# A change to a kernel

A Trainium2 kernel in raw Bass. Each change is traced through the code before it is run; then its result is given, and at the end why.

## The inputs

The reference program's inputs, by name, type and shape:

~~~text
x: float32 [8, 256, 1024]
ctx_4096: float32 [8, 256, 1024]
L0_xattn_Wq: float32 [1024, 1024]
L0_xattn_bq: float32 [1024]
L0_xattn_Wk: float32 [1024, 1024]
L0_xattn_bk: float32 [1024]
L0_ffn_qweight: int32 [128, 1024]
L0_ffn_qzeros: int32 [8, 128]
L0_ffn_scales: float32 [8, 1024]
L0_ffn_bias: float32 [1024]
L0_ffn_g_idx: int32 [1024]
~~~

## The kernel

This version passes the check below. Parts that the changes do not touch are left out, as marked.

~~~python
from contextlib import ExitStack
import concourse.bass as bass
from concourse import mybir
ALU = mybir.AluOpType
ACT = mybir.ActivationFunctionType
AX_X = mybir.AxisListType.X
F32 = mybir.dt.float32
F32R = mybir.dt.float32r
BF16 = mybir.dt.bfloat16
I32 = mybir.dt.int32
P = 128
HALF = 512
EPS = 1e-5
NIB = 4
MASK = (1 << NIB) - 1
QUADRANTS = (0, 32, 64)
KB = 1024
LEFT = ("a11", "a12", "s2", "s1", "s3", "s4", "a22")
RIGHT = ("b11", "b21", "t2", "t1", "t3", "b22", "t4")
N_PROD = len(LEFT)
def wait(eng, sem, events):
    if events > 0:
        eng.wait_ge(sem, events)
class Order:
    def __init__(self, eng, sem):
        self.eng, self.sem, self.k = eng, sem, 0
    def link(self, ins):
        ins.then_inc(self.sem, 1)
        self.k += 1
        self.eng.wait_ge(self.sem, self.k)
def xattn_ffn_kernel(nc, x, ctx, Wq, bq, Wk, bk, qweight, qzeros, scales, bias, g_idx, out):
    B, S, D = x.shape
    G = scales.shape[0]
    assert ctx.shape == x.shape and S == 2 * P and D == 2 * HALF and bq.shape[0] == D
    NB = D // P
    QT = S // P
    PACK = 32 // NIB
    assert NB == PACK == B == 8 and qweight.shape[0] == P
    SCALE = 1.0 / float(D) ** 0.5
    PAIRS = B // 2
    KH = NB // 2
    x_rows = x.rearrange("b (t p) d -> b p t d", p=P)
    ctx_rows = ctx.rearrange("b (t p) d -> b p t d", p=P)
    out_rows = out.rearrange("b (t p) d -> b p t d", p=P)
# ... lines 45 to 53 stand in the diff
        BASE = 16512
        def at(name, kb, shape, dt):
            return nc.alloc_sbuf_tensor_at(name, shape, dt, offset=BASE + int(kb * KB)).ap()
# ... lines 57 to 60 left out
        pid = at("pid", 0.59375, [P, 1], F32)
        pidi = at("pidi", 0.625, [P, 1], I32)
        stats = at("stats", 0.65625, [P, QT, 2, 6], F32)
        mv = at("mv", 0.75, [P, QT, 2], F32)
        pairs = at("pairs", 0.78125, [P, 8, 2], F32)
        rstd, power, rmax, nmax, ebias, esum, rsum, ones2 = (pairs[:, i, :] for i in range(8))
# ... lines 67 to 73 stand in the diff
        DW = D + 2
        SEG = DW // 3
# ... lines 76 to 85 left out
        qz_n = at("qz_n", 30, [P, D], I32)
        qz = at("qz", 50, [P, P], I32)
        KT = QUADRANTS[-1] + G
        xT_hi = at("xT_hi", 66, [P, NB, 2 * S], F32R)
# ... lines 90 to 95 stand in the diff
        packed = at("packed", 182.25, [P, D], I32)
# ... lines 97 to 103 stand in the diff
        cT_hi = [at(f"cT_hi{i}", kb, [P, NB, S], F32R) for i, kb in enumerate((178.25, 66))]
        cT_lo = [at(f"cT_lo{i}", kb, [P, NB, S], F32R) for i, kb in enumerate((186.25, 74))]
        tT_hi = [at(f"tT_hi{i}", kb, [P, NB, S], F32R) for i, kb in enumerate((98.0625, 106.0625, 194.25))]
        tT_lo = [at(f"tT_lo{b}", slot[b], [P, NB, S], F32R) for b in range(B)]
        cin = [at(f"cin{i}", kb, [P, QT, D], F32) for i, kb in enumerate((162.25, 170.25, 58))]
        xres = [at(f"xres{b}", slot[b], [P, QT, D], F32) for b in range(B)]
# ... lines 110 to 121 stand in the diff
        l_sum = {n: at(f"l_sum_{n}", l_place[n] + 2, [P, HALF], F32) for n in ("s1", "s2", "s3", "s4")}
        a21 = at("a21", 204.25, [P, HALF], F32)
        yin = at("yin", 58, [P, QT, D], F32)
        bias_rows = at("bias_rows", 200.25, [P, D], F32)
        bank = [stack.enter_context(nc.psum_tensor(f"bank{i}", [P, HALF], F32)) for i in range(8)]
# ... lines 127 to 133 left out
        s_m, s_mhi, s_mlo = sem("proj_summed"), sem("proj_hi_done"), sem("proj_lo_done")
        s_wcol, s_uacc = sem("wcol_done"), sem("u_by_partition")
# ... lines 136 to 142 stand in the diff
        s_xtr, s_xhi, s_xlo = sem("xn_transposed"), sem("xT_hi_done"), sem("xT_lo_done")
        s_xused = sem("xT_tile_used")
        s_t, s_tev, s_tsh, s_tsl = sem("t_summed"), sem("t_evicted"), sem("t_split_hi"), sem("t_split_lo")
# ... lines 146 to 164 stand in the diff
        def pv_bank(b, g):
            return bank[5 + (4 * b + g) % 3]
# ... lines 167 to 170 left out
        def c_bank(b, u):
            return bank[(3 if b else 6) + u % 2]
        def y_bank(f, name):
            return bank[dict(a21=3, a22=4, a11=0, a12=3)[name] if f == 0 else dict(a21=4, a22=5, a11=6, a12=7)[name]]
        ORDER = (4, 5, 6, 7, 0, 1, 2, 3)
# ... lines 176 to 197 stand in the diff
            def load_wq(b):
                sp.dma_start(wq_stage[b % 2], wq_rows[:, :, b * P:(b + 1) * P]).then_inc(s_wql[b % 2], 16)
            def first_wq(h, done):
                cs = slice(KH * h, KH * (h + 1))
                sp.dma_start(wq_stage[0][:, cs, :], wq_rows[:, cs, 0:P]).then_inc(done, 16)
            first_wq(0, s_wq0)
            for h, done in enumerate((s_wk0, s_wkl[0])):
                cols = slice(h * HALF, (h + 1) * HALF)
                sp.dma_start(wk_stage[0][:, cols], wk_rows[:, 0, cols]).then_inc(done, 16)
# ... lines 207 to 222 left out
            sp.dma_start(packed, qweight).then_inc(s_pk, 16)
# ... lines 224 to 227 left out
                load_wq(b)
            def load_ctx(b):
# ... lines 230 to 235 stand in the diff
                    sp.wait_ge(s_cnlo, 4 * (b - 2))
                    sp.wait_ge(s_ctr, 4 * (b - 2))
                sp.dma_start(cin[b % 3], ctx_rows[b]).then_inc(s_cl[b % 3], 16)
            def load_x(b):
                sp.wait_ge(s_sc, NB * (b + 1))
                sp.dma_start(xres[b], x_rows[b]).then_inc(s_xrl[b % 2], 16)
# ... lines 242 to 275 stand in the diff
                if 0 < b <= KH:
                    store_x1(b - 1)
                if b == 1:
                    sp.dma_start(bias_rows, bias.rearrange("(o n) -> o n", o=1).broadcast_to([P, D])).then_inc(s_bias, 16)
# ... lines 280 to 288 stand in the diff
                    if f == B - 1 and t == 1:
                        sp.wait_ge(s_acc, N_PROD * f + 5)
                        sp.dma_start(rows[:, 1, HALF:D], x1_of(f)[:, 1, HALF:D]).then_inc(s_st[f % KH], 16)
                        sp.wait_ge(s_acc, N_PROD * f + 7)
                        sp.dma_start(rows[:, 1, 0:HALF], x1_of(f)[:, 1, 0:HALF]).then_inc(s_st[f % KH], 16)
                    else:
                        sp.wait_ge(s_acc, N_PROD * f + n + 1)
# ... lines 296 to 302 stand in the diff
        def _(pool):
            order = Order(pool, s_pool)
            order.link(pool.memset(ident, 0.0))
            pool.affine_select(out=ident, in_=ident, compare_op=ALU.not_equal, fill=1.0,
# ... lines 307 to 310 left out
            pool.memset(gid_i[0:KT, :], 0).then_inc(s_const, 1)
            pool.memset(sc_f[0:KT, :], 0.0).then_inc(s_const, 1)
            pool.memset(zz[0:KT, :], 0.0).then_inc(s_const, 1)
# ... lines 314 to 324 left out
            def rsqrt(n):
                pool.wait_ge(s_stat, n + 1)
                pool.tensor_tensor(rstd, mv[:, :, 1], power, ALU.pow).then_inc(s_rstd, 1)
# ... lines 328 to 330 left out
            def ctx_lo(b):
                for h in range(2 * QT):
                    kt, cols = h // 2, slice(h % 2 * HALF, (h % 2 + 1) * HALF)
# ... lines 334 to 357 stand in the diff
                    pool.wait_ge(s_lsum, 4 * f + L_SUM["s2" if name == "s1" else "s4"] + 1)
                pool.tensor_tensor(l_lo[name], l_sum[name], l_hi[name].bitcast(F32), ALU.subtract).then_inc(s_llo_p, 1)
            def add_bias(f):
                if f == 0:
                    pool.wait_ge(s_bias, 16)
                pool.wait_ge(s_yn, QT * (f + 1))
                for t in range(QT):
# ... lines 365 to 371 stand in the diff
            for f in range(B):
# ... lines 373 to 379 left out
        def _(act):
            def copy(out_, in_):
                return act.activation(out_, in_, ACT.Copy)
# ... lines 383 to 394 left out
            for h, loaded in enumerate((s_wk0, s_wkl[0])):
                cols = slice(h * HALF, (h + 1) * HALF)
# ... lines 397 to 415 left out
            for b in range(NB):
# ... lines 417 to 424 left out
                for n in range(3):
                    act.wait_ge(s_m, 3 * b + n + 1)
                    cols = slice(n * SEG, min((n + 1) * SEG, D))
                    copy(m_hi[:, b, cols], bank[3 * (b % 2) + n][:, 0:cols.stop - cols.start]).then_inc(s_mhi, 1)
            for u in range(4, NB):
                x_hi(0, u)
            for h in range(2):
                act.wait_ge(s_wr, h + 1)
                copy(wrow[:, h * HALF:(h + 1) * HALF], bank[4 + h][:, :]).then_inc(s_wrow, 1)
# ... lines 434 to 441 stand in the diff
                copy(cT_hi[b > 0][:, 2 * u:2 * u + 2, :], c_bank(b, u)[:, :].rearrange("p (k q) -> p k q", k=2)
                     ).then_inc(s_chi, 1)
# ... lines 444 to 451 stand in the diff
                else:
                    act.wait_ge(s_sc, NB * (b - 1))
                act.wait_ge(s_tev, NB * (b // 2 + 1))
                copy(tT_hi[b % 2 if b else 2][:, ks, :], t_pair[b // 2][:, b % 2, ks, :]).then_inc(s_tsh, 1)
            def ctx_hi(b):
# ... lines 457 to 459 left out
                else:
# ... lines 461 to 486 stand in the diff
            def p_hi(b):
# ... lines 488 to 503 stand in the diff
            def left_hi(b, name):
                n = LEFT.index(name)
                wait(act, s_ff, N_PROD * (b - 1) + n + 1)
                if name in l_sum:
                    act.wait_ge(s_lsum, 4 * b + L_SUM[name] + 1)
                    copy(l_hi[name], l_sum[name]).then_inc(s_lhi, 1)
# ... lines 510 to 516 stand in the diff
                    c_hi(b + 1, 0)
# ... lines 518 to 527 left out
                else:
                    a21_copy(0)
                    act.wait_ge(s_cnlo, 4 * (B - 1))
# ... lines 531 to 545 stand in the diff
            act.wait_ge(s_pv, 4 * B)
            left_hi(0, "a22")
# ... lines 548 to 552 left out
        def _(dve):
            order = Order(dve, s_dve)
            def low(out_, full, hi, done):
                return dve.tensor_tensor(out_, full, hi.bitcast(F32), ALU.subtract).then_inc(done, 1)
# ... lines 557 to 608 left out
            def x_stats(b):
                dve.wait_ge(s_xl[b % 2], 16 * (b // 2 + 1))
                ln_stats(xin[:, b % 2, :, :])
            def x_apply(b):
                ln_apply(xin[:, b % 2, :, :], b, s_xn)
            def x_lo(p, u):
                dve.wait_ge(s_xhi, NB * p + u + 1)
                low(xT_lo[:, u, :], bank[6 + u % 2][:, :], xT_hi[:, u, :], s_xlo)
            dve.wait_ge(s_const, 8)
            for b in range(NB):
# ... lines 619 to 632 left out
                for n in range(3):
                    dve.wait_ge(s_mhi, 3 * b + n + 1)
                    cols = slice(n * SEG, min((n + 1) * SEG, D))
# ... lines 636 to 646 left out
            def row_terms(b):
                if b == 0:
                    dve.wait_ge(s_wrow, 2)
                dve.wait_ge(s_xn, QT * (b + 1))
                for t in range(QT):
                    for h in range(2):
                        cols = slice(h * HALF, (h + 1) * HALF)
                        i = QT * b + t
                        order.link(dve.tensor_tensor_reduce(junk, xin[:, b % 2, t, cols], wrow[:, cols], 1.0, 0.0,
                                                            ALU.mult, ALU.add, cdot[:, h, i:i + 1]))
                cols = slice(QT * b, QT * (b + 1))
                order.link(dve.scalar_tensor_tensor(out=ccur[:, cols], in0=cdot[:, 0, cols], scalar=bsum[:, 1:2],
                                                    in1=cdot[:, 1, cols], op0=ALU.add, op1=ALU.add))
# ... lines 660 to 719 stand in the diff
            def invert_sum(b):
                dve.wait_ge(s_e, QT * (b + 1))
                wait(dve, s_x1, 4 * b)
                order.link(dve.reciprocal(rsum, esum))
            def residual(b, g):
                if g == 0:
                    dve.wait_ge(s_xrl[b % 2], 16 * (b // 2 + 1))
                q, cols = g // 2, slice(g % 2 * HALF, (g % 2 + 1) * HALF)
# ... lines 728 to 750 stand in the diff
                if name == "s1":
                    dve.wait_ge(s_a21, b + 1)
                    dve.wait_ge(s_ytr, 4 * b + 2)
                    ins = dve.tensor_tensor(l_sum["s1"], y_bank(b, "a22")[:, :], a21, ALU.add)
                elif name == "s2":
                    dve.wait_ge(s_lhi, N_PROD * b + L_HI["a11"] + 1)
                    dve.wait_ge(s_lsum, 4 * b + 1)
                    ins = dve.tensor_tensor(l_sum["s2"], l_sum["s1"], y_bank(b, "a11")[:, :], ALU.subtract)
                elif name == "s3":
                    ins = dve.tensor_tensor(l_sum["s3"], y_bank(b, "a11")[:, :], a21, ALU.subtract)
                else:
                    dve.wait_ge(s_lhi, N_PROD * b + L_HI["a12"] + 1)
                    dve.wait_ge(s_lsum, 4 * b + 2)
                    ins = dve.tensor_tensor(l_sum["s4"], y_bank(b, "a12")[:, :], l_sum["s2"], ALU.subtract)
                ins.then_inc(s_lsum, 1)
            def left_lo(b, name):
                dve.wait_ge(s_lhi, N_PROD * b + L_HI[name] + 1)
# ... lines 768 to 774 stand in the diff
                if f == 0:
                    dve.wait_ge(s_cnlo, 4 * (B - 2))
# ... lines 777 to 787 stand in the diff
                    p_lo(b - 1)
# ... lines 789 to 795 stand in the diff
                    c_lo(b + 1, 3)
                else:
                    left_sum(0, "s1")
# ... lines 799 to 825 stand in the diff
            left_sum(0, "s4")
            def added(f, n):
                dve.wait_ge(s_ff, N_PROD * f + n + 1)
# ... lines 829 to 831 left out
                if n in (1, 4, 5):
                    dve.wait_ge(s_acc, N_PROD * f + {1: 1, 4: 4, 5: 3}[n])
                part = x1_of(f)[:, t, h * HALF:(h + 1) * HALF]
                dve.tensor_tensor(part, part, prod_bank(f, n)[:, :], ALU.add).then_inc(s_acc, 1)
# ... lines 836 to 867 left out
        def _(pe):
# ... lines 869 to 889 left out
            for b in range(NB):
                for c in range(NB):
# ... lines 892 to 897 left out
                    for n in range(3):
                        cols = slice(n * SEG, (n + 1) * SEG)
# ... lines 900 to 916 left out
            def w_row():
                pe.wait_ge(s_wcol, NB)
                pe.wait_ge(s_mlo, 3 * NB)
                for n in range(NB):
                    ins = pe.matmul(bank[4 + n // 4][:, n % 4 * P:(n % 4 + 1) * P],
# ... lines 922 to 937 stand in the diff
                if b == 0:
                    pe.wait_ge(s_xlo, NB * PAIRS)
                    if u >= 2:
                        pe.wait_ge(s_clo, u - 1)
                else:
                    if b == 1 and u == 0:
                        pe.wait_ge(s_tev, NB * PAIRS)
                    wait(pe, s_clo, 4 * b + u - 1)
# ... lines 946 to 950 left out
            for p in range(PAIRS):
                for j in range(NB):
# ... lines 953 to 958 left out
                    for i in range(NB):
# ... lines 960 to 969 left out
                        for u in X_TR.get((p, j, i), ()):
                            x_tr(p + (j > 0), u)
# ... lines 972 to 979 stand in the diff
                pe.wait_ge(s_e, QT * (b + 1))
                wait(pe, s_plo, b)
# ... lines 982 to 986 left out
            def pv(b):
                pe.wait_ge(s_plo, b + 1)
                for g in range(4):
                    q, cols = g // 2, slice(g % 2 * HALF, (g % 2 + 1) * HALF)
                    wait(pe, s_x1, 4 * b + g - 2)
# ... lines 992 to 1044 left out
            def product(b, n):
# ... lines 1046 to 1054 left out
                elif n == 3:
                    wait(pe, s_acc, N_PROD * (b - 1) + 6)
                    if b == 0:
                        pe.wait_ge(s_lsum, 3)
                else:
                    pe.wait_ge(s_acc, N_PROD * b + {2: 1, 4: 3, 5: 4, 6: 5}[n])
# ... lines 1061 to 1064 left out
                    pe.wait_ge(s_llo_p, 4 * b + L_LO_P[name] + 1)
                fresh = n in (0, 1, 3)
# ... lines 1067 to 1080 stand in the diff
                    product(b, n)
                    if b == 0 and n == 1:
# ... lines 1083 to 1090 left out
def kernel(**inputs):
# ... lines 1092 to 1096 left out
    for name in _INS:
        a = np.ascontiguousarray(inputs[name])
        arrays[f"in_{name}"] = a
        args.append(nc.dram_tensor(f"in_{name}", a.shape, mybir.dt.from_np(a.dtype), kind="ExternalInput").ap())
# ... lines 1101 to 1103 left out
~~~

## The check

Each version is built for the chip and then run in the instruction-level simulator with its race detector on. The run must end, and the outputs must be finite and agree with the reference within bounds. A version can fail by a data race, a semaphore race, a deadlock, NaN or inf, wrong values, a read of memory that it has not written, or a refusal by the build. The simulator fills memory that was never written with NaN and refuses most reads of bytes that still belong to an earlier tile. The race detector takes semaphore waits and drains, with what follows from them, as order. Queue order serves between TensorE's matmuls and transposes, except in the row-tile case below; on another engine it does not order a compute instruction's write after an earlier compute instruction's read, whatever the distance. It also counts as data races, when nothing orders them, two engines on one PSUM bank and 32-partition quadrant, reads included; two matmuls from different row tiles of one tiling mode into one bank and quadrant; and two Pool instructions in which different Q7 cores both read or both write the same 16 partitions, the cores being counted from each operand's start partition. A wait on an engine's compute instruction covers its earlier compute instructions. Most reads of SBUF or PSUM bytes last written under another tensor's name are refused, padding included.

## Change 1, to the kernel above

~~~diff
--- before.py
+++ after.py
@@ -45,9 +45,7 @@
     wq_rows = Wq.rearrange("(p c) i -> p c i", c=NB)
     wk_rows = Wk.rearrange("(p c) j -> p c j", c=NB)
     x1_dram = nc.dram_tensor("x1_scratch", [KH, P, QT, D], F32).ap()
-    w_dram = nc.dram_tensor("w_scratch", [D, D], F32).ap()
-    w_by_nibble = w_dram.rearrange("(p t) o -> t p o", t=PACK)
-    w_by_tile = w_dram.rearrange("(t p) o -> t p o", p=P)
+    r_dram = nc.dram_tensor("right_scratch", [KH, P, 2 * N_PROD, HALF], F32).ap()
     with ExitStack() as stack:
         def sem(name):
             return stack.enter_context(nc.semaphore(name))
@@ -67,7 +65,7 @@
         cdot = at("cdot", 0.84375, [P, 2, 2 * B], F32)
         ccur = at("ccur", 0.96875, [P, 2 * B], F32)
         bcols = at("bcols", 1.03125, [P, 2, NB], F32)
-        onehot = at("onehot", 1.25, [P, P], BF16)
+        onehot = [at(f"onehot{i}", 1.25 + 0.25 * i, [P, P], BF16) for i in range(2)]
         jcol = at("jcol", 1.09375, [P, NB], F32)
         m_hi = at("m_hi", 2, [P, NB, D], F32R)
         m_lo = at("m_lo", 34, [P, NB, D], F32R)
@@ -90,6 +88,14 @@
         xT_lo = at("xT_lo", WKL, [P, NB, 2 * S], F32R)
         slot = [kb + 8 * i for kb in (130.25, 146.25, 82, 114.0625) for i in range(2)]
         t_pair = [at(f"t_pair{p}", slot[2 * p], [P, 2, NB, S], F32) for p in range(PAIRS)]
+        w_kb = [192.25, slot[6], slot[6], 192.25]
+        sum_kb = [slot[7], slot[7], slot[7], 170.25]
+        wt = [[at(f"wt{k}_{i}", w_kb[k] + 4 * i, [P, D], F32) for i in range(2)] for k in range(KH)]
+        part_kb = [dict(b11=w_kb[k], b12=w_kb[k] + 2, b21=w_kb[k] + 4, b22=w_kb[k] + 6, t1=sum_kb[k], t2=sum_kb[k] + 2,
+                        t3=sum_kb[k] + 4, t4=sum_kb[k] + 6) for k in range(KH)]
+        part = [{n: at(f"part{k}_{n}", kb, [P, HALF], F32) for n, kb in part_kb[k].items()} for k in range(KH)]
+        part_lo = [{n: at(f"part_lo{k}_{n}", part_kb[k][n], [P, HALF], F32R) for n in RIGHT} for k in range(KH)]
+        part_hi = [at(f"part_hi{i}", 202.25 + 2 * i, [P, HALF], F32R) for i in range(2)]
         xin = at("xin", 162.25, [P, 2, QT, D], F32)
         wrow = at("wrow", 178.25, [P, D], F32)
         uacc = wrow
@@ -97,7 +103,6 @@
         gid = at("gid", 186.25, [P, D], BF16)
         s3 = at("s3", 188.25, [P, D], BF16)
         zz = at("zz", 190.25, [P, D], BF16)
-        wt = [at(f"wt{i}", 192.25 + 4 * i, [P, D], F32) for i in range(2)]
         junk = at("junk", 200.25, [P, HALF], F32)
         cn_hi = at("cn_hi", 178.25, [P, QT, D], F32R)
         cn_lo = at("cn_lo", 186.25, [P, QT, D], F32R)
@@ -110,12 +115,13 @@
         prob = at("prob", 194.25, [P, QT, S], F32)
         pT_hi = at("pT_hi", 196.25, [P, QT, S], F32R)
         pT_lo = at("pT_lo", 198.25, [P, QT, S], F32R)
-        places = [[2 + 28 * k + 2 * i for i in range(14)] for k in range(2)]
-        places.append([slot[0] + 2 * i for i in range(14)])
-        places.append([slot[0] + 28, slot[0] + 30] + [66 + 2 * i for i in range(8)] + [106.0625 + 2 * i for i in range(4)])
-        r_hi = [[at(f"r_hi{k}_{n}", places[k][2 * n], [P, HALF], F32R) for n in range(N_PROD)] for k in range(KH)]
-        r_lo = [[at(f"r_lo{k}_{n}", places[k][2 * n + 1], [P, HALF], F32R) for n in range(N_PROD)] for k in range(KH)]
-        r_full = [[at(f"r_full{k}_{n}", places[k][2 * n + 1], [P, HALF], F32) for n in range(N_PROD)] for k in range(KH)]
+        r_tile = [at(f"r_tile{k}", kb, [P, 2 * N_PROD, HALF], F32R) for k, kb in enumerate((2, 30, slot[0]))]
+        r_last = [at(f"r_last{i}", kb, [P, m, HALF], F32R) for i, (kb, m) in enumerate(((slot[0] + 28, 2), (66, 8), (106.0625, 4)))]
+        def right(k, m):
+            if k < KH - 1:
+                return r_tile[k][:, m, :]
+            i, first = (0, 0) if m < 2 else (1, 2) if m < 10 else (2, 10)
+            return r_last[i][:, m - first, :]
         l_place = dict(a11=162.25, a12=166.25, s2=98.0625, s1=102.0625, s4=170.25, s3=174.25, a22=178.25)
         l_hi = {n: at(f"l_hi_{n}", kb, [P, HALF], F32R) for n, kb in l_place.items()}
         l_lo = {n: at(f"l_lo_{n}", kb + 2, [P, HALF], F32R) for n, kb in l_place.items()}
@@ -136,7 +142,9 @@
         s_bks, s_tbl, s_oh = sem("bk_parts"), sem("tables_made"), sem("onehot_made")
         s_g, s_w = sem("gathered"), sem("weights_half_made")
         s_pk = sem("packed_loaded")
-        s_wst = [sem(f"weights_stored{i}") for i in range(2)]
+        s_rsum, s_rhi, s_rlo = sem("right_sums"), sem("right_hi"), sem("right_lo")
+        s_hst = [sem(f"right_hi_stored{i}") for i in range(2)]
+        s_lst = {n: sem(f"right_lo_of_{n}_stored") for n in RIGHT}
         s_u, s_wr, s_wrow, s_cons = sem("u_summed"), sem("wrow_summed"), sem("wrow_copied"), sem("u_beta_done")
         s_xl = [sem(f"x_loaded{i}") for i in range(2)]
         s_stat, s_rstd, s_xn, s_dot = sem("ln_stats"), sem("ln_rstd"), sem("xn_done"), sem("row_terms")
@@ -146,19 +154,18 @@
         s_cl = [sem(f"ctx_loaded{i}") for i in range(3)]
         s_ctr, s_chi, s_clo = sem("ctx_transposed"), sem("cT_hi_done"), sem("cT_lo_done")
         s_cnhi, s_cnlo = sem("cn_hi_done"), sem("cn_lo_done")
-        s_sc, s_eb, s_e, s_rs = sem("scored"), sem("exp_bias"), sem("exp_done"), sem("sum_inverted")
+        s_sc, s_mx, s_nm, s_eb, s_e = sem("scored"), sem("row_max"), sem("negated_max"), sem("exp_bias"), sem("exp_done")
         s_ptr, s_phi, s_plo = sem("prob_transposed"), sem("pT_hi_done"), sem("pT_lo_done")
         s_pv, s_x1 = sem("pv_summed"), sem("x1_done")
         s_xrl = [sem(f"xres_loaded{i}") for i in range(2)]
         s_x1st = [sem(f"x1_stored{i}") for i in range(KH)]
-        s_wl = [sem(f"weights_loaded{k}") for k in range(KH)]
-        s_wl11 = sem("last_b11_loaded")
-        s_rsum, s_rhi, s_rlo, s_rlo3 = sem("right_sums"), sem("right_hi"), sem("right_lo"), sem("last_blocks_lo")
+        s_rl3 = [sem(f"last_right_loaded{i}") for i in range(N_PROD)]
+        s_rl = [sem(f"right_loaded{k}") for k in range(KH - 1)]
         s_yn, s_bias = sem("yn_done"), sem("bias_loaded")
         s_ytr, s_a21, s_lsum = sem("yn_transposed"), sem("a21_copied"), sem("left_sums")
         s_lhi, s_llo_d, s_llo_p = sem("left_hi"), sem("left_lo_of_blocks"), sem("left_lo_of_sums")
         s_ff, s_acc = sem("product_made"), sem("product_added")
-        s_rl = [sem(f"x1_loaded{i}") for i in range(KH)]
+        s_x1l = [sem(f"x1_loaded{i}") for i in range(KH)]
         s_rb = sem("res_plus_bias")
         s_st = [sem(f"out_stored{i}") for i in range(KH)]
         s_dve, s_pool = sem("vector_order"), sem("gpsimd_order")
@@ -176,22 +183,26 @@
         def x1_of(f):
             return xres[KH + f % KH]
         block = stack.enter_context(nc.Block())
-        PICK = {(0, 1): 0, (0, 3): 1}
-        PICK.update({(p, 2 * i): 3 * p - 1 + i for p in (1, 2) for i in range(3)})
+        PICK = {2: 0, 4: 1, 8: 2, 10: 3, 15: 4, 17: 5, 21: 6, 23: 7}
+        SUMS = (6, 12, 19, 25)
+        def nibble(i):
+            return i // 2 + KH * (i % 2)
+        SPLIT_ORDER = ("b11", "b21", "b22", "t1", "t2", "t3", "t4")
+        HI_AT, LO_AT = {}, {}
+        for k in range(KH):
+            for i in range(N_PROD):
+                HI_AT.setdefault(SUMS[k] + i // 2, []).append((k, i))
+                LO_AT.setdefault(SUMS[k] + 1 + i // 2, []).append((k, i))
         X_TR = {}
         for p in range(PAIRS - 1):
             X_TR[p, NB - 2, NB - 1] = (0, 1)
             for u in range(2, NB - 1):
                 X_TR[p, NB - 1, u + 1] = (u,)
             X_TR[p + 1, 0, 1] = (NB - 1,)
-        SPLIT = {1: 0, 3: 1, 5: 2}
         L_HI = {n: i for i, n in enumerate(("a11", "s1", "s2", "a12", "s3", "s4", "a22"))}
         L_SUM = {n: i for i, n in enumerate(("s1", "s2", "s3", "s4"))}
         L_LO_D = {n: i for i, n in enumerate(("a11", "a12", "a22"))}
         L_LO_P = {n: i for i, n in enumerate(("s2", "s1", "s3", "s4"))}
-        R_HI = {n: i for i, n in enumerate(("b11", "b21", "b22", "t1", "t2", "t3", "t4"))}
-        R_LO = {n: i for i, n in enumerate(("b11", "t1", "b22", "t3", "b21", "t2", "t4"))}
-        LATE = ("t1", "b22", "t3", "t2", "t4")
         R_SUM = {n: i for i, n in enumerate(("t1", "t2", "t3", "t4"))}
         @block.sync
         def _(sp):
@@ -230,6 +241,9 @@
                 if b < 2:
                     sp.wait_ge(s_xtr, NB * PAIRS)
                     sp.wait_ge(s_dot, B)
+                    if b == 1:
+                        for name in R_SUM:
+                            sp.wait_ge(s_lst[name], 16 * KH)
                 elif b == 2:
                     sp.wait_ge(s_t, NB * PAIRS)
                 else:
@@ -242,34 +256,48 @@
             def store_x1(b):
                 sp.wait_ge(s_x1, 4 * b + 4)
                 sp.dma_start(x1_dram[b], xres[b]).then_inc(s_x1st[b], 16)
-            def load_w(k, name, done):
-                n = LEFT.index({"b11": "a11", "b21": "a12", "b22": "s4", "b12": "a22"}[name])
-                rows, cols = k + KH * (name[1] == "2"), (name[2] == "2") * HALF
-                sp.dma_start(r_full[k][n], w_by_tile[rows][:, cols:cols + HALF]).then_inc(done, 16)
+            def store_right(k, i, low):
+                n, g = RIGHT.index(SPLIT_ORDER[i]), N_PROD * k + i
+                if low:
+                    sp.wait_ge(s_rlo, g + 1)
+                    name = SPLIT_ORDER[i]
+                    sp.dma_start(r_dram[k][:, 2 * n + 1, :], part_lo[k][name].bitcast(F32)).then_inc(s_lst[name], 16)
+                else:
+                    sp.wait_ge(s_rhi, g + 1)
+                    sp.dma_start(r_dram[k][:, 2 * n, :], part_hi[g % 2].bitcast(F32)).then_inc(s_hst[g % 2], 16)
+            def load_right(k, lo, hi):
+                sp.dma_start(r_tile[k][:, 2 * lo:2 * hi, :].bitcast(F32), r_dram[k][:, 2 * lo:2 * hi, :]).then_inc(s_rl[k], 16)
+            def load_last_right(n):
+                i, first = (0, 0) if n < 1 else (1, 1) if n < 5 else (2, 5)
+                ms = slice(2 * (n - first), 2 * (n - first) + 2)
+                sp.dma_start(r_last[i][:, ms, :].bitcast(F32), r_dram[KH - 1][:, 2 * n:2 * n + 2, :]).then_inc(s_rl3[n], 16)
             for p in range(PAIRS):
                 for j in range(NB):
+                    n = NB * p + j
                     if j == 1 and p + 1 < PAIRS:
                         sp.wait_ge(s_xtr, NB * (p + 1))
                         for bt in range(2):
                             sp.wait_ge(s_dot, 2 * p + bt + 1)
                             sp.dma_start(xin[:, bt, :, :], x_rows[2 * p + 2 + bt]).then_inc(s_xl[bt], 16)
-                    if (p, j - 2) in PICK:
-                        t = PICK[p, j - 2]
-                        sp.wait_ge(s_w, 2 * t + 2)
-                        sp.dma_start(w_by_nibble[t], wt[t % 2]).then_inc(s_wst[t % 2], 16)
-            load_ctx(0)
+                    if n == NB * (PAIRS - 1) + 1:
+                        load_ctx(0)
+                    for k, i in HI_AT.get(n, ()):
+                        store_right(k, i, False)
+                    for k, i in LO_AT.get(n, ()):
+                        store_right(k, i, True)
             load_ctx(1)
-            for n in range(2):
-                sp.wait_ge(s_wst[n], 16 * 4)
+            for r in range(2):
+                sp.wait_ge(s_hst[r], 16 * (N_PROD * KH // 2))
+            for name in RIGHT:
+                sp.wait_ge(s_lst[name], 16 * KH)
             load_ctx(2)
-            for k in range(2):
-                for name in ("b11", "b12", "b21", "b22"):
-                    load_w(k, name, s_wl[k])
+            load_right(0, 0, 3)
+            chunks = {0: ((0, 3, 5), (0, 5, 7)), 1: ((1, 0, 3),), 2: ((1, 3, 5),), 3: ((1, 5, 7),),
+                      5: ((2, 0, 3), (2, 3, 5), (2, 5, 7))}
             for b in range(B):
                 if b == B - 1:
                     sp.wait_ge(s_sc, NB * B)
-                    for name in ("b21", "b12", "b22"):
-                        load_w(KH - 1, name, s_wl[KH - 1])
+                    load_last_right(1)
                 load_x(b)
                 if b + 3 < B:
                     load_ctx(b + 3)
@@ -280,9 +308,12 @@
                 if b == 5:
                     for n in range(KH):
                         sp.wait_ge(s_x1st[n], 16)
-                    for name in ("b11", "b12", "b21", "b22"):
-                        load_w(2, name, s_wl[2])
-                    load_w(KH - 1, "b11", s_wl11)
+                for chunk in chunks.get(b, ()):
+                    load_right(*chunk)
+                if b == 5:
+                    load_last_right(0)
+            for n in range(2, N_PROD):
+                load_last_right(n)
             for f in range(B):
                 for t, n in enumerate((5, 6)):
                     rows = out_rows[ORDER[f]]
@@ -296,7 +327,7 @@
                         sp.dma_start(rows[:, t, :], x1_of(f)[:, t, :]).then_inc(s_st[f % KH], 16)
                 if f + KH < B:
                     sp.wait_ge(s_st[f], 32)
-                    sp.dma_start(x1_of(f), x1_dram[ORDER[f + KH]]).then_inc(s_rl[f], 16)
+                    sp.dma_start(x1_of(f), x1_dram[ORDER[f + KH]]).then_inc(s_x1l[f], 16)
             for n in range(KH):
                 sp.wait_ge(s_st[n], 64 + 16 * (n == KH - 1))
         @block.gpsimd
@@ -334,24 +365,18 @@
                     pool.wait_ge(s_cnhi, QT * b + kt + 1)
                     pool.tensor_tensor(cn_lo[:, kt, cols], cin[b % 3][:, kt, cols], cn_hi[:, kt, cols].bitcast(F32),
                                        ALU.subtract).then_inc(s_cnlo, 1)
-            def right_lo(k, names):
-                for name in names:
-                    n = RIGHT.index(name)
-                    pool.wait_ge(s_rhi, N_PROD * k + R_HI[name] + 1)
-                    last = dict(b11="t1", t1="t2", b22="t3", b21="t4", t2="t4").get(name)
-                    if last:
-                        pool.wait_ge(s_rsum, 4 * k + R_SUM[last] + 1)
-                    pool.tensor_tensor(r_lo[k][n], r_full[k][n], r_hi[k][n].bitcast(F32),
-                                       ALU.subtract).then_inc(s_rlo, 1)
-            made = list(R_LO)
+            def t_lo(b):
+                for h in range(2):
+                    ks = slice(KH * h, KH * (h + 1))
+                    pool.wait_ge(s_tsh, 2 * b + h + 1)
+                    pool.tensor_tensor(tT_lo[b][:, ks, :], t_pair[b // 2][:, b % 2, ks, :],
+                                       tT_hi[b % 2 if b else 2][:, ks, :].bitcast(F32), ALU.subtract).then_inc(s_tsl, 1)
+            t_lo(0)
             for b in range(B - 1):
+                t_lo(b + 1)
                 if b == B - 2:
                     rsqrt(B)
                 ctx_lo(b)
-                if b in SPLIT:
-                    right_lo(SPLIT[b], made[:3])
-                elif b - 1 in SPLIT:
-                    right_lo(SPLIT[b - 1], made[3:])
             def left_lo(f, name):
                 pool.wait_ge(s_lhi, N_PROD * f + L_HI[name] + 1)
                 if name in ("s1", "s2"):
@@ -365,7 +390,6 @@
                     pool.tensor_tensor(x1_of(f)[:, t, :], x1_of(f)[:, t, :], bias_rows, ALU.add).then_inc(s_rb, 1)
             add_bias(0)
             ctx_lo(B - 1)
-            right_lo(KH - 1, LATE)
             for name in L_LO_P:
                 left_lo(0, name)
             rsqrt(B + 1)
@@ -434,8 +458,8 @@
             def c_hi(b, u):
                 act.wait_ge(s_ctr, 4 * b + u + 1)
                 if b == 0:
-                    act.wait_ge(s_w, 2 * NB)
-                    act.wait_ge(s_wst[0], 16 * 4)
+                    for name in RIGHT:
+                        act.wait_ge(s_lst[name], 16 * (KH if name not in R_SUM else KH - 1))
                     act.wait_ge(s_dot, B)
                 elif b > 1:
                     act.wait_ge(s_sc, NB * (b - 1) + 2 * u + 2)
@@ -444,8 +468,8 @@
             def t_hi(b, h):
                 ks = slice(KH * h, KH * (h + 1))
                 if b == 0:
-                    act.wait_ge(s_wst[0], 16 * 4)
-                    act.wait_ge(s_wst[1], 16 * 4)
+                    for name in ("b11", "b21", "b22"):
+                        act.wait_ge(s_lst[name], 16 * KH)
                     act.wait_ge(s_dot, B)
                 elif b < 3:
                     act.wait_ge(s_t, NB * PAIRS)
@@ -461,26 +485,46 @@
                     act.wait_ge(s_sc, NB)
                 for kt in range(QT):
                     copy(cn_hi[:, kt, :], cin[b % 3][:, kt, :]).then_inc(s_cnhi, 1)
+            def right_hi(k, i):
+                name, g = SPLIT_ORDER[i], N_PROD * k + i
+                if name in R_SUM:
+                    act.wait_ge(s_rsum, 4 * k + R_SUM[name] + 1)
+                else:
+                    act.wait_ge(s_w, 4 * k + dict(b11=1, b21=3, b22=4)[name])
+                wait(act, s_hst[g % 2], 16 * (g // 2))
+                copy(part_hi[g % 2], part[k][name]).then_inc(s_rhi, 1)
             act.wait_ge(s_cons, 2)
             for p in range(PAIRS):
                 for j in range(NB):
                     n = NB * p + j
                     if p == PAIRS - 1:
-                        if j in (2, 3):
-                            t_hi(0, j - 2)
                         if j > KH:
+                            if j < NB - 1:
+                                t_hi(0, j - KH - 1)
                             c_hi(0, j - KH - 1)
                     elif j == NB - 1:
                         for u in range(NB - 1):
                             x_hi(p + 1, u)
+                    for k, i in HI_AT.get(n, ()):
+                        right_hi(k, i)
                     act.wait_ge(s_t, n + 1)
+                    if n == NB * (PAIRS - 1):
+                        for name in RIGHT:
+                            act.wait_ge(s_lst[name], 16 * (KH - 1))
                     act.activation(t_pair[p][:, :, j, :], bank[n % 4][:, :].rearrange("p (b q) -> p b q", b=2),
                                    ACT.Identity, bias=ucol[:, j:j + 1]).then_inc(s_tev, 1)
                 if p < PAIRS - 1:
                     x_hi(p + 1, NB - 1)
             c_hi(0, 3)
             def exps(b):
-                act.wait_ge(s_eb, b + 1)
+                act.wait_ge(s_mx, b + 1)
+                cols = [ccur[:, QT * b + q:QT * b + q + 1] for q in range(QT)]
+                for q in range(QT):
+                    act.activation(nmax[:, q:q + 1], rmax[:, q:q + 1], ACT.Identity, bias=cols[q], scale=SCALE).then_inc(s_nm, 1)
+                act.wait_ge(s_nm, QT * (b + 1))
+                for q in range(QT):
+                    act.activation(ebias[:, q:q + 1], nmax[:, q:q + 1], ACT.Identity, bias=cols[q], scale=-1.0).then_inc(s_eb, 1)
+                act.wait_ge(s_eb, QT * (b + 1))
                 for q in range(QT):
                     act.activation(prob[:, q, :], bank[b % 2][:, q * S:(q + 1) * S], ACT.Exp, bias=ebias[:, q:q + 1],
                                    scale=SCALE, accum_out=esum[:, q:q + 1]).then_inc(s_e, 1)
@@ -488,16 +532,6 @@
                 act.wait_ge(s_ptr, b + 1)
                 wait(act, s_pv, 4 * b)
                 copy(pT_hi.rearrange("p k q -> p (k q)"), bank[2][:, :]).then_inc(s_phi, 1)
-            def right_hi(k, names):
-                for name in names:
-                    n = RIGHT.index(name)
-                    if name in R_SUM:
-                        act.wait_ge(s_rsum, 4 * k + R_SUM[name] + 1)
-                    elif k == KH - 1:
-                        act.wait_ge(*((s_wl11, 16) if name == "b11" else (s_wl[k], 16 * 3)))
-                    else:
-                        act.wait_ge(s_wl[k], 16 * 4)
-                    copy(r_hi[k][n], r_full[k][n]).then_inc(s_rhi, 1)
             def a21_copy(b):
                 act.wait_ge(s_ytr, 4 * b + 1)
                 copy(a21, y_bank(b, "a21")[:, :]).then_inc(s_a21, 1)
@@ -510,7 +544,6 @@
                 else:
                     act.wait_ge(s_ytr, 4 * b + 1 + ("a21", "a22", "a11", "a12").index(name))
                     copy(l_hi[name], y_bank(b, name)[:, :]).then_inc(s_lhi, 1)
-            made = list(R_HI)
             for b in range(B):
                 if b + 1 < B:
                     t_hi(b + 1, 0)
@@ -531,15 +564,8 @@
                     for name in ("a11", "s1", "s2", "a12"):
                         left_hi(0, name)
                 exps(b)
-                if b in SPLIT:
-                    right_hi(SPLIT[b], made[:3])
-                elif b - 1 in SPLIT:
-                    right_hi(SPLIT[b - 1], made[3:])
-                if b == B - 1:
-                    right_hi(KH - 1, made[:3])
                 ctx_hi(b)
             p_hi(B - 1)
-            right_hi(KH - 1, made[3:])
             act.wait_ge(s_cnlo, 4 * B)
             left_hi(0, "s3")
             left_hi(0, "s4")
@@ -660,60 +686,78 @@
                 order.link(dve.tensor_scalar(ccur[:, cols], ccur[:, cols], SCALE, None, ALU.mult))
                 dve.sem_inc(s_dot, 1)
             gid_t = gid[0:KT, :].rearrange("g (q t) -> g t q", t=PACK)
-            def pick(t):
-                if t == 0:
+            def pick(i):
+                k, t = i // 2, nibble(i)
+                if i == 0:
                     dve.wait_ge(s_pk, 16)
-                wait(dve, s_g, 2 * t)
-                dve.tensor_scalar(onehot[0:KT, :], gid_t[:, t, :], pid[0:KT, 0:1], None, ALU.is_equal).then_inc(s_oh, 1)
-                wait(dve, s_wst[t % 2], 16 * (t // 2))
-                order.link(dve.tensor_single_scalar(wt[t % 2].bitcast(I32), packed, MASK, ALU.bitwise_and))
-                if t < NB - 1:
-                    order.link(dve.tensor_single_scalar(packed, packed, NIB, ALU.logical_shift_right))
-            def weights(t, h):
+                wait(dve, s_g, 2 * i - 2)
+                dve.tensor_scalar(onehot[i % 2][0:KT, :], gid_t[:, t, :], pid[0:KT, 0:1], None, ALU.is_equal
+                                  ).then_inc(s_oh, 1)
+                if k >= 2:
+                    for name in ("b11",) if i % 2 == 0 else ("b21", "b22"):
+                        dve.wait_ge(s_lst[name], 16 * (k - 1 + (k == 2)))
+                order.link(dve.tensor_scalar(wt[k][i % 2].bitcast(I32), packed, NIB * t, MASK,
+                                             ALU.logical_shift_right, ALU.bitwise_and))
+            def weights(i, h):
                 cols = slice(h * HALF, (h + 1) * HALF)
-                dve.wait_ge(s_g, 2 * t + h + 1)
-                order.link(dve.scalar_tensor_tensor(out=wt[t % 2][:, cols], in0=wt[t % 2][:, cols].bitcast(I32), scalar=0.0,
-                                                    in1=bank[4][:, :], op0=ALU.not_equal, op1=ALU.subtract))
-                dve.tensor_tensor(wt[t % 2][:, cols], wt[t % 2][:, cols], bank[5][:, :], ALU.mult).then_inc(s_w, 1)
+                w = wt[i // 2][i % 2][:, cols]
+                dve.wait_ge(s_g, 2 * i + h + 1)
+                order.link(dve.scalar_tensor_tensor(out=w, in0=w.bitcast(I32), scalar=0.0, in1=bank[4][:, :],
+                                                    op0=ALU.not_equal, op1=ALU.subtract))
+                dve.tensor_tensor(w, w, bank[5][:, :], ALU.mult).then_inc(s_w, 1)
+            def right_sums(k):
+                f = part[k]
+                if k == KH - 1:
+                    dve.wait_ge(s_xtr, NB * PAIRS)
+                dve.wait_ge(s_w, 4 * k + 4)
+                for i, (name, in0, in1, before) in enumerate((("t1", "b12", "b11", 0), ("t2", "b22", "t1", 1),
+                                                              ("t3", "b22", "b12", 0), ("t4", "b21", "t2", 2))):
+                    wait(dve, s_lst[name], 16 * k)
+                    if before:
+                        dve.wait_ge(s_rsum, 4 * k + before)
+                    dve.tensor_tensor(f[name], f[in0], f[in1], ALU.subtract).then_inc(s_rsum, 1)
+            def right_lo(k, i):
+                name = SPLIT_ORDER[i]
+                dve.wait_ge(s_rhi, N_PROD * k + i + 1)
+                dve.wait_ge(s_rsum, 4 * k + 4)
+                low(part_lo[k][name], part[k][name], part_hi[(N_PROD * k + i) % 2], s_rlo)
             def c_lo(b, u):
                 dve.wait_ge(s_chi, 4 * b + u + 1)
                 low(cT_lo[b > 0][:, 2 * u:2 * u + 2, :], c_bank(b, u)[:, :].rearrange("p (k q) -> p k q", k=2),
                     cT_hi[b > 0][:, 2 * u:2 * u + 2, :], s_clo)
-            def t_lo(b, h):
-                ks = slice(KH * h, KH * (h + 1))
-                dve.wait_ge(s_tsh, 2 * b + h + 1)
-                low(tT_lo[b][:, ks, :], t_pair[b // 2][:, b % 2, ks, :], tT_hi[b % 2 if b else 2][:, ks, :], s_tsl)
             row_terms(0)
             row_terms(1)
             for p in range(PAIRS):
                 for j in range(NB):
+                    n = NB * p + j
+                    if j == NB - 1 and p + 1 < PAIRS:
+                        for u in range(NB - 1):
+                            x_lo(p + 1, u)
                     for h in range(2):
-                        if (p, j - 1 - h) in PICK:
-                            weights(PICK[p, j - 1 - h], h)
-                    if (p, j) in PICK:
-                        pick(PICK[p, j])
+                        if n - 1 - h in PICK:
+                            weights(PICK[n - 1 - h], h)
+                    if n in PICK:
+                        pick(PICK[n])
+                    if n in SUMS:
+                        right_sums(SUMS.index(n))
+                    for k, i in LO_AT.get(n, ()):
+                        right_lo(k, i)
                     if p < PAIRS - 1:
-                        if j in (1, 2):
-                            x_stats(2 * p + 1 + j)
-                            x_apply(2 * p + 1 + j)
-                        if j in (3, 4):
-                            row_terms(2 * p - 1 + j)
-                    else:
                         if j in (2, 3):
-                            t_lo(0, j - 2)
-                        if j > KH:
-                            c_lo(0, j - KH - 1)
+                            x_stats(2 * p + j)
+                            x_apply(2 * p + j)
+                        if j in (4, 5):
+                            row_terms(2 * p - 2 + j)
+                    elif j > KH:
+                        c_lo(0, j - KH - 1)
                 if p < PAIRS - 1:
-                    for u in range(NB):
-                        x_lo(p + 1, u)
+                    x_lo(p + 1, NB - 1)
             c_lo(0, 3)
-            def softmax_bias(b):
+            def row_max(b):
                 dve.wait_ge(s_sc, NB * (b + 1))
-                cols = slice(QT * b, QT * (b + 1))
-                order.link(dve.tensor_reduce(rmax, bank[b % 2][:, :].rearrange("p (q s) -> p q s", q=QT), AX_X, ALU.max))
-                order.link(dve.scalar_tensor_tensor(out=nmax, in0=rmax, scalar=SCALE, in1=ccur[:, cols],
-                                                    op0=ALU.mult, op1=ALU.add))
-                dve.tensor_tensor(ebias, ccur[:, cols], nmax, ALU.subtract).then_inc(s_eb, 1)
+                wait(dve, s_eb, QT * b)
+                dve.tensor_reduce(rmax, bank[b % 2][:, :].rearrange("p (q s) -> p q s", q=QT), AX_X, ALU.max
+                                  ).then_inc(s_mx, 1)
             def p_lo(b):
                 dve.wait_ge(s_phi, b + 1)
                 low(pT_lo.rearrange("p k q -> p (k q)"), bank[2][:, :], pT_hi.rearrange("p k q -> p (k q)"), s_plo)
@@ -728,23 +772,6 @@
                 dve.wait_ge(s_pv, 4 * b + g + 1)
                 dve.scalar_tensor_tensor(out=xres[b][:, q, cols], in0=pv_bank(b, g)[:, :], scalar=rsum[:, q:q + 1],
                                          in1=xres[b][:, q, cols], op0=ALU.mult, op1=ALU.add).then_inc(s_x1, 1)
-            def right_sum(k, name):
-                if name == "t1":
-                    dve.wait_ge(s_wl[k], 16 * (3 if k == KH - 1 else 4))
-                    if k == KH - 1:
-                        dve.wait_ge(s_wl11, 16)
-                b11, b21, t2, t1, t3, b22, t4 = r_full[k]
-                b12 = t4
-                out_, in0, in1, before = dict(t1=(t1, b12, b11, 0), t2=(t2, b22, t1, 1),
-                                              t3=(t3, b22, b12, 0), t4=(t4, b21, t2, 3))[name]
-                if before:
-                    dve.wait_ge(s_rsum, 4 * k + before)
-                dve.tensor_tensor(out_, in0, in1, ALU.subtract).then_inc(s_rsum, 1)
-            def right_block_lo(name, last):
-                n = RIGHT.index(name)
-                dve.wait_ge(s_rhi, N_PROD * (KH - 1) + R_HI[name] + 1)
-                dve.wait_ge(s_rsum, 4 * (KH - 1) + R_SUM[last] + 1)
-                low(r_lo[KH - 1][n], r_full[KH - 1][n], r_hi[KH - 1][n], s_rlo3)
             def left_sum(b, name):
                 n = LEFT.index(name)
                 wait(dve, s_ff, N_PROD * (b - 1) + n + 1)
@@ -768,7 +795,7 @@
                 low(l_lo[name], y_bank(b, name)[:, :], l_hi[name], s_llo_d)
             def y_stats(f):
                 if f >= KH:
-                    dve.wait_ge(s_rl[f - KH], 16)
+                    dve.wait_ge(s_x1l[f - KH], 16)
                 ln_stats(x1_of(f))
             def y_apply(f):
                 dve.wait_ge(s_rstd, B + f + 1)
@@ -777,11 +804,11 @@
                     dve.wait_ge(s_ctr, 4 * (B - 2))
                 wait(dve, s_ytr, 4 * f)
                 for t in range(QT):
-                    dve.tensor_scalar(yin[:, t, :], x1_of(f)[:, t, :], mv[:, t, 0:1], rstd[:, t:t + 1],
-                                      ALU.subtract, ALU.mult).then_inc(s_yn, 1)
+                    dve.tensor_scalar(yin[:, t, :].rearrange("q (k p) -> q k p", k=NB),
+                                      x1_of(f)[:, t, :].rearrange("q (p k) -> q k p", k=NB),
+                                      mv[:, t, 0:1], rstd[:, t:t + 1], ALU.subtract, ALU.mult).then_inc(s_yn, 1)
             for b in range(B):
                 if b + 1 < B:
-                    t_lo(b + 1, 0)
                     c_lo(b + 1, 0)
                     c_lo(b + 1, 1)
                 if b > 0:
@@ -789,7 +816,6 @@
                     invert_sum(b - 1)
                 if b + 1 < B:
                     c_lo(b + 1, 2)
-                    t_lo(b + 1, 1)
                     if b == B - 2:
                         dve.wait_ge(s_x1, 4 * (KH + 1))
                         y_stats(0)
@@ -799,27 +825,13 @@
                     left_sum(0, "s2")
                     left_lo(0, "a11")
                     left_lo(0, "a12")
-                softmax_bias(b)
-                if b + 1 < B:
-                    if b > 0:
-                        for g in range(4):
-                            residual(b - 1, g)
-                    if b in SPLIT:
-                        for name in R_SUM:
-                            right_sum(SPLIT[b], name)
-                    if b == B - 2:
-                        y_apply(0)
-            residual(B - 2, 0)
-            residual(B - 2, 1)
-            right_sum(KH - 1, "t1")
-            right_block_lo("b11", "t1")
-            residual(B - 2, 2)
-            right_sum(KH - 1, "t2")
-            residual(B - 2, 3)
-            right_sum(KH - 1, "t3")
-            right_sum(KH - 1, "t4")
+                row_max(b)
+                if b > 0:
+                    for g in range(4):
+                        residual(b - 1, g)
+                if b == B - 2:
+                    y_apply(0)
             p_lo(B - 1)
-            right_block_lo("b21", "t4")
             invert_sum(B - 1)
             dve.wait_ge(s_cnlo, 4 * B)
             left_sum(0, "s3")
@@ -922,16 +934,16 @@
                                     wcol[:, n:n + 1].broadcast_to([P, P]), ident, start=True, stop=True)
                     if n % 4 == 3:
                         ins.then_inc(s_wr, 1)
-            def gather(t, h):
+            def gather(i, h):
                 cols = slice(h * HALF, (h + 1) * HALF)
-                if t == 0 and h == 0:
+                if i == 0 and h == 0:
                     pe.wait_ge(s_tbl, 2)
                     pe.wait_ge(s_wrow, 2)
                 if h == 0:
-                    pe.wait_ge(s_oh, t + 1)
-                wait(pe, s_w, 2 * t + h)
-                pe.matmul(bank[4][:, :], onehot[0:KT, :], zz[0:KT, cols], start=True, stop=True)
-                pe.matmul(bank[5][:, :], onehot[0:KT, :], s3[0:KT, cols], start=True, stop=True).then_inc(s_g, 1)
+                    pe.wait_ge(s_oh, i + 1)
+                wait(pe, s_w, 2 * i + h)
+                pe.matmul(bank[4][:, :], onehot[i % 2][0:KT, :], zz[0:KT, cols], start=True, stop=True)
+                pe.matmul(bank[5][:, :], onehot[i % 2][0:KT, :], s3[0:KT, cols], start=True, stop=True).then_inc(s_g, 1)
             def c_tr(b, u):
                 if u == 0:
                     pe.wait_ge(s_cl[b % 3], 16 * (b // 3 + 1))
@@ -972,8 +984,8 @@
                     if n == 0:
                         w_row()
                     for h in range(2):
-                        if (p, j - h) in PICK:
-                            gather(PICK[p, j - h], h)
+                        if n - h in PICK:
+                            gather(PICK[n - h], h)
                     if p == PAIRS - 1 and j >= KH:
                         c_tr(0, j - KH)
             def p_tr(b):
@@ -1067,14 +1079,12 @@
                 for k in range(KH):
                     if b == 0:
                         if k < KH - 1:
-                            pe.wait_ge(s_rlo, N_PROD * k + R_LO[RIGHT[n]] + 1)
-                        elif n < 2:
-                            pe.wait_ge(s_rlo3, n + 1)
+                            pe.wait_ge(s_rl[k], 16 * 3)
                         else:
-                            pe.wait_ge(s_rlo, N_PROD * k + LATE.index(RIGHT[n]) + 1)
+                            pe.wait_ge(s_rl3[n], 16)
                     ks = slice(k * P, (k + 1) * P)
                     ins = three(prod_bank(b, n)[:, :], l_hi[name][:, ks], l_lo[name][:, ks],
-                                r_hi[k][n], r_lo[k][n], fresh and k == 0, k == KH - 1)
+                                right(k, 2 * n), right(k, 2 * n + 1), fresh and k == 0, k == KH - 1)
                 ins.then_inc(s_ff, 1)
             for b in range(B):
                 for n in range(N_PROD):
~~~

### Trace

1. Hunks in order.
- DRAM: `w_dram` goes, `r_dram` [4,128,14,512] comes.
- `onehot` doubles (1.25, 1.5 KiB).
- New `wt[k][i]`, `part`, `part_lo` at `w_kb`/`sum_kb`; `part_hi` at 202.25, 204.25.
- `r_tile`, `r_last`, `right()` replace `r_hi/r_lo/r_full`.
- New semaphores `s_hst`, `s_lst`, `s_rl`, `s_rl3`, `s_mx`, `s_nm`; `s_x1l` is a rename.
- `PICK`, `SUMS`, `HI_AT`, `LO_AT` are keyed by n = 8p+j.
- SP: `store_right`, `load_right`, `load_last_right`; `load_ctx(0)` moves to n=25.
- Pool: gains `t_lo`, loses `right_lo`.
- ACT: `right_hi` in the n loop, new waits in `c_hi`/`t_hi`, bias arithmetic in `exps`.
- DVE: `pick`, `weights`, `right_sums`, `right_lo`, `row_max`, x work shifted, `y_apply` permuted.
- PE: `gather(i,h)`, waits in `product`.

2. Addresses. slot = 130.25, 138.25, 146.25, 154.25, 82, 90, 114.0625, 122.0625. So `w_kb` = 192.25, 114.0625, 114.0625, 192.25 and `sum_kb` = 122.0625 three times, then 170.25. `part_hi[1]` ends at 206.25 KiB, where `a21` already ends; no growth. `onehot[1]` ends at 1.75 KiB, below `m_hi` at 2.

3. Names. `pick` and `weights` write under `wt{k}_{i}`. `right_sums(0)` runs `tensor_tensor(f["t1"], f["b12"], f["b11"])` with `f = part[0]`. Each `part[k][n]` is its own `at(f"part{k}_{n}", ...)`. `part0_b12` lies at 194.25 KiB and `part0_b11` at 192.25, the two halves of `wt0_0`. Does anything write them under the `part` name? Writers of `part[k][...]`: only `right_sums`, for t1..t4. b11, b12, b21, b22 are last written by `dve.tensor_tensor(w, w, bank[5]...)` with `w = wt[i // 2][i % 2][:, cols]`.

4. Is that a refused read? The check refuses most reads of bytes last written under another tensor's name. The passing code has a comparable pair: ACT writes `t_pair[p]` at `slot[2p]` and reads it as `t_pair`, the same name. `r_full` was loaded and read as `r_full`; `r_lo` was written and read as `r_lo`. `xres[b]` is loaded before being read. `uacc = wrow` is one object. `qz_n`, `cT_hi`, `cn_hi` are written under their own name in the printed lines. So the passing code's overlays always rewrite before reading, and the new `part` blocks do not. The reads of `part0_b12`/`part0_b11` (DVE, n=6) and `copy(part_hi[0], part[0]["b11"])` (ACT, n=6, after `s_w >= 1`) meet bytes last written as `wt0_0`. This happens on every schedule that reaches n=6.

5. Can something fail before n=6? PICK 2:0 and 4:1. `pick(0)` at n=2 writes `onehot[0]`, `wt0_0`; PE `gather(0,0)` at n=2 waits `s_oh >= 1`; `weights(0,0)` at n=3 waits `s_g >= 1`; `gather(0,1)` waits `s_w >= 1`; `weights(0,1)` at n=4. `pick(1)` at n=4 waits `s_g >= 0`, skipped, and writes `onehot[1]`, unused so far. `pick(2)` waits `s_g >= 2` before rewriting `onehot[0]`, which covers both `gather(0,·)`. `weights(1,1)` at n=6 comes before `right_sums(0)` in the DVE body, giving `s_w` = 4 = 4·0+4. The chain up to n=6 is live and ordered.

6. Build legality. `tensor_scalar(wt.bitcast(I32), packed, NIB*t, MASK, logical_shift_right, bitwise_and)` pairs two bit operations on int32; shifts 0..28 stay under 32. The Trainium skill, "DVE: scalar operands, raw-bit mode, write accounting and state across instructions", states that logical shifts and AND are exact in bit mode. The DMAs bitcast F32R to F32 on the SBUF side, so no cast lands on SP; "DMA: Bandwidth & Descriptors" ties casting to GpSimd, and dtypes here match. The ACT `Identity` with a pointer bias has the form of the `ucol` use. The `y_apply` views are [128, 8, 128] on both sides. No printed operand is refused. Semaphore count rises by about 14; `sem` total is not printed in full.

7. `part_hi` ring. g = 7k+i. `right_hi` waits `s_hst[g%2] >= 16·(g//2)`: g=2 waits 16, the store of g=0. Does the overwrite at g=2 also follow DVE's `right_lo(0,0)`, which reads `part_hi[0]`? HI_AT[6] holds i=0,1; HI_AT[7] holds i=2,3; LO_AT[7] holds i=0,1. ACT's g=2 copy waits `s_w >= 4` and `s_hst[0] >= 16`. The store of g=0 is issued by SP at n=6 after `s_rhi >= 1` only. SP's `s_rlo` waits come at n=7, after the hi stores of n=7. ACT's n=6 `s_t` wait ties to PE, whose printed DVE waits at that point, `s_oh` and `s_w` among them, are all raised before `right_lo(0,0)` in DVE order. So no printed wait puts the write of g=2 after DVE's read for g=0: a second fault, a write-after-read race on `part_hi0`. It arises at ACT's n=7, and the g=0 copy of step 4 precedes it on the same queue: the g=2 wait on `s_hst[0]` needs that copy to have completed.

8. `s_hst` counts. 28 stores, 14 per ring; final wait 16·(7·4//2) = 224 matches. Each store on a ring is issued after its copy, which waited for the prior store, so one is in flight at a time.

9. `s_lst`. Four stores per name, 64 at end. `right_sums(k)` waits 16k on t names before rewriting: k=1 at n=12 needs k=0's stores (LO_AT 7..10). `pick(2)`, `pick(3)` write `wt1` at 114.0625, the first weight blocks there. `pick(4)` (k=2) waits `s_lst["b11"] >= 16·(1+1)` = 32, the k=1 store; `pick(6)` (k=3) waits 16·2 = 32, more than the 16 needed, met by n=13. b12 of k=1 is read only by DVE; the `s_lst` wait follows from `s_rlo`, a later DVE instruction, which covers it.

10. t_pair[3] occupies 114.0625–130.0625. ACT at n=24 waits all `s_lst >= 48`; k=2's lo stores are at LO_AT 20..23. Live, provided SP is not stuck: SP at n=25 runs `load_ctx(0)`, after those stores.

11. k=3 sums at 170.25 overlay `xin[:,1]` and `cin1`. `right_sums(3)` waits `s_xtr >= 32`; `row_terms(7)` ran at p=2, j=5, under `order.link`. `load_ctx(1)` waits t stores at 64.

12. `t_hi(0,·)` writes 194.25–202.25 after b11/b21/b22 reach 64 (LO_AT 26, 27), at ACT n=29, 30. `c_hi(0,·)` writes 178.25–186.25. `junk` at 200.25 is covered by `s_dot >= 8`.

13. `s_rl[k] >= 48` with three loads each: k=0 (0,3),(3,5),(5,7); k=1 three; k=2 three. Only the full count is waited on. `load_right(0,0,3)` into 2 KiB follows `load_ctx(2)`'s `s_t >= 32`, which frees `m_hi`. The late `load_last_right(2..6)` into 66 and 106 follow `s_sc >= 64`.

14. Softmax. `row_max(b)` waits `s_eb >= 2b` before rewriting `rmax`; ACT orders `nmax` and `ebias` by `s_nm`, `s_eb`. ebias = ccur − (SCALE·rmax + ccur), as before. Permutation: weight row 8p+t pairs with `yin` block t via `"q (p k) -> q k p"`; `nibble(2k)` = k, `nibble(2k+1)` = k+4 give the b1x and b2x rows. Consistent.

15. Ranking. The read of `part0_b11`/`part0_b12`, bytes last written as `wt0_0`, occurs at n=6 on every schedule and comes before the unordered `part_hi0` overwrite at n=7, which depends on it. The run is expected to stop at the refused read; the race of step 7 is the next candidate should the name check not fire on these fixed-offset tensors.

Verdict before the run: it reads memory that it has not written, or goes out of bounds (chance of passing: 3 in 100).

### Result

The version read memory that it had not written, or went out of bounds.

~~~text
RuntimeError: Attempt to read data for sbuf tensor part0_b11_95 (id: 52) accessed memory that's potentially conflicting with
  - wt0_0_87 (line 54, 
~~~

## Trying a fix

Steps 3 and 4 found this fault. The refused read of `part0_b11_95` (id 52) is the read of `part[0]["b11"]`; the conflicting `wt0_0_87` is the tensor `weights` wrote. The message is cut after "line 54,". Step 7's unordered `part_hi` overwrite is mended in the same patch.

~~~diff
--- before.py
+++ after.py
@@ -94,5 +94,7 @@
         part_kb = [dict(b11=w_kb[k], b12=w_kb[k] + 2, b21=w_kb[k] + 4, b22=w_kb[k] + 6, t1=sum_kb[k], t2=sum_kb[k] + 2,
                         t3=sum_kb[k] + 4, t4=sum_kb[k] + 6) for k in range(KH)]
-        part = [{n: at(f"part{k}_{n}", kb, [P, HALF], F32) for n, kb in part_kb[k].items()} for k in range(KH)]
+        part = [{n: at(f"part{k}_{n}", part_kb[k][n], [P, HALF], F32) for n in ("t1", "t2", "t3", "t4")} for k in range(KH)]
+        for k in range(KH):
+            part[k].update({f"b{r + 1}{c + 1}": wt[k][r][:, c * HALF:(c + 1) * HALF] for r in range(2) for c in range(2)})
         part_lo = [{n: at(f"part_lo{k}_{n}", part_kb[k][n], [P, HALF], F32R) for n in RIGHT} for k in range(KH)]
         part_hi = [at(f"part_hi{i}", 202.25 + 2 * i, [P, HALF], F32R) for i in range(2)]
@@ -493,4 +495,5 @@
                     act.wait_ge(s_w, 4 * k + dict(b11=1, b21=3, b22=4)[name])
                 wait(act, s_hst[g % 2], 16 * (g // 2))
+                wait(act, s_rlo, g - 1)
                 copy(part_hi[g % 2], part[k][name]).then_inc(s_rhi, 1)
             act.wait_ge(s_cons, 2)
~~~

The four weight blocks become slices of `wt[k][0]` and `wt[k][1]`, so sums, copies and subtractions read them under the name that wrote them, at the same addresses. `s_rlo >= g - 1` puts each reuse of `part_hi` after the subtraction of product g - 2, which DVE reaches at the same n without needing ACT's later copies, so no cycle is seen. The risk is a fault in the unprinted lines or in the later phases, which the refused read hid. Chance of passing: 66 in 100.

The patched version passed the check.

The run confirms that the two edits together pass; it was not made on a chip. The slices only quiet the name check: instructions, addresses and values stay the same, so on a chip they alter nothing, and nothing of the change is lost. The `s_rlo` hunk closes step 7's race by the code, but no run tested it alone; it adds only the order that the reuse of `part_hi` needs. The forecast's "at the same n" is false for the first two products of each later k. For g = 7 and g = 8, ACT copies them at n=12, while DVE reaches g = 5 and g = 6 at n=9 and n=10; g = 14, 15, 21 and 22 are alike. DVE reaches the needed subtraction at an earlier n there, so the wait still closes no cycle.

## Why change 1 failed

The check's rule decides it: most reads of bytes last written under another tensor's name are refused, and this read is one of them. Before the change, each block was loaded and read as `r_full`, so one name served writer and reader. By the code the refused bytes are the intended ones, and `s_w` orders them; only the checker objects. The `part_hi` overwrite falls under the data-race rule instead, and unlike the name conflict it would be a true unordered overwrite on a chip.

The trace in hindsight. Step 3 decided it and holds: the only writer of the b blocks uses the name `wt{k}_{i}`. Step 4 reaches the right end, but is false in "`qz_n`, `cT_hi`, `cn_hi` are written under their own name in the printed lines": `qz_n` is only declared there, so "always rewrite before reading" rested on left-out lines. Step 6 is false in "rises by about 14": 21 semaphores come and 9 go, net 12. Step 7 rested partly on PE waits that are left out; the patched version adds the `s_rlo` wait that its finding calls for, though no run shows that race. The first result settles step 15's doubt: the name check does fire on fixed-offset tensors. The patched version's pass shows that the build accepts step 6's operands.

To carry over. When a change declares a second tensor at the address of an existing one in order to read part of it, check that some instruction writes those bytes under the new name before the first read; a slice of the written tensor keeps the name.
